# Retuned placement constants, weight loads moved to the sync queue, and adjusted start-up dependencies in the Restormer block's planned schedule

A Trainium2 kernel in Tile, reviewed for correctness before it was run.

## The reference

~~~python
import numpy as np
import jax
import jax.numpy as jnp
def _softmax(x, axis=-1):
    return jax.nn.softmax(x, axis=axis)
def _gelu(x):
    return jax.nn.gelu(x, approximate=True)
def _silu(x):
    return jax.nn.silu(x)
def _sigmoid(x):
    return jax.nn.sigmoid(x)
def _layernorm(x, axis=-1, eps=1e-5):
    m = jnp.mean(x, axis=axis, keepdims=True)
    v = jnp.var(x, axis=axis, keepdims=True)
    return (x - m) / jnp.sqrt(v + eps)
def _scatter_add(tgt, idx, src, axis=0):
    return tgt.at[idx].add(src)
def _segment_sum(src, seg, n):
    return jax.ops.segment_sum(src, seg, n)
kernel_name = 'mk_conv_seq_d1_conv_nchw128_649724'
def setup_inputs(seed: int = 0):
    np.random.seed(seed)
    _w = jnp.asarray
    def _rec_inputs():
        import jax
        import jax.numpy as jnp
        _gk = jax.random.key(seed)
        x = -0.0003482 + 1 * jax.random.normal(jax.random.fold_in(_gk, 1), (16, 128, 96, 96), jnp.float32)
        return x
    x = _rec_inputs()
    def _L0_conv_setup():
        import jax, jax.numpy as jnp
        import numpy as np
        from jax import lax
        B, C, H, W = (16, 128, 96, 96)
        HEADS = 8
        HEAD_DIM = C // HEADS
        HID = 4 * C
        EPS = 1e-05
        def _layernorm(x, w, b):
            mu = jnp.mean(x, axis=-1, keepdims=True)
            var = jnp.mean(jnp.square(x - mu), axis=-1, keepdims=True)
            return (x - mu) / jnp.sqrt(var + EPS) * w + b
        def _l2norm(x):
            n = jnp.sqrt(jnp.sum(jnp.square(x), axis=-1, keepdims=True))
            return x / jnp.maximum(n, 1e-12)
        def _attention(xn, wq, wk, wv, wp):
            b, h, w, c = xn.shape
            q = xn @ wq.T
            k = xn @ wk.T
            v = xn @ wv.T
            def split(t):
                return t.reshape(b, h * w, HEADS, HEAD_DIM).transpose(0, 2, 3, 1)
            q, k, v = (split(q), split(k), split(v))
            q = _l2norm(q)
            k = _l2norm(k)
            scale = HEAD_DIM ** (-0.5)
            attn = jnp.einsum('bhcn,bhdn->bhcd', q, k) * scale
            attn = jax.nn.softmax(attn, axis=-1)
            out = jnp.einsum('bhcd,bhdn->bhcn', attn, v)
            out = out.transpose(0, 3, 1, 2).reshape(b, h, w, c)
            return out @ wp.T
        def _ffn(xn_nchw, w_in, w_dw, w_out):
            h1 = jnp.einsum('bchw,oc->bohw', xn_nchw, w_in[:, :, 0, 0])
            h2 = lax.conv_general_dilated(h1, w_dw, window_strides=(1, 1), padding=((1, 1), (1, 1)), dimension_numbers=('NCHW', 'OIHW', 'NCHW'), feature_group_count=HID)
            h3 = jax.nn.gelu(h2, approximate=False)
            return jnp.einsum('bchw,oc->bohw', h3, w_out[:, :, 0, 0])
        key = jax.random.key(seed)
        ks = jax.random.split(key, 12)
        def lin(k, o, i):
            return (jax.random.normal(k, (o, i), jnp.float32) / np.sqrt(i)).astype(jnp.float32)
        return {'x': jax.random.normal(ks[0], (B, C, H, W), jnp.float32), 'ln1_w': jnp.ones((C,), jnp.float32), 'ln1_b': jnp.zeros((C,), jnp.float32), 'wq': lin(ks[1], C, C), 'wk': lin(ks[2], C, C), 'wv': lin(ks[3], C, C), 'wp': lin(ks[4], C, C), 'ln2_w': jnp.ones((C,), jnp.float32), 'ln2_b': jnp.zeros((C,), jnp.float32), 'w_in': (jax.random.normal(ks[5], (HID, C, 1, 1), jnp.float32) / np.sqrt(C)).astype(jnp.float32), 'w_dw': (jax.random.normal(ks[6], (HID, 1, 3, 3), jnp.float32) / 3.0).astype(jnp.float32), 'w_out': (jax.random.normal(ks[7], (C, HID, 1, 1), jnp.float32) / np.sqrt(HID)).astype(jnp.float32)}
    _L0_conv_all = _L0_conv_setup()
    _L0_conv_in = {k: v for k, v in _L0_conv_all.items() if k in ('ln1_w', 'ln1_b', 'wq', 'wk', 'wv', 'wp', 'ln2_w', 'ln2_b', 'w_in', 'w_dw', 'w_out', )}
    del _L0_conv_all
    return {
        "x": x,
        "L0_conv_ln1_w": _L0_conv_in["ln1_w"],
        "L0_conv_ln1_b": _L0_conv_in["ln1_b"],
        "L0_conv_wq": _L0_conv_in["wq"],
        "L0_conv_wk": _L0_conv_in["wk"],
        "L0_conv_wv": _L0_conv_in["wv"],
        "L0_conv_wp": _L0_conv_in["wp"],
        "L0_conv_ln2_w": _L0_conv_in["ln2_w"],
        "L0_conv_ln2_b": _L0_conv_in["ln2_b"],
        "L0_conv_w_in": _L0_conv_in["w_in"],
        "L0_conv_w_dw": _L0_conv_in["w_dw"],
        "L0_conv_w_out": _L0_conv_in["w_out"],
    }
def reference(x, L0_conv_ln1_w, L0_conv_ln1_b, L0_conv_wq, L0_conv_wk, L0_conv_wv, L0_conv_wp, L0_conv_ln2_w, L0_conv_ln2_b, L0_conv_w_in, L0_conv_w_dw, L0_conv_w_out):
    import jax
    import jax.numpy as jnp
    def _L0_conv_ref(x, ln1_w, ln1_b, wq, wk, wv, wp, ln2_w, ln2_b, w_in, w_dw, w_out):
        import jax, jax.numpy as jnp
        import numpy as np
        from jax import lax
        B, C, H, W = (16, 128, 96, 96)
        HEADS = 8
        HEAD_DIM = C // HEADS
        HID = 4 * C
        EPS = 1e-05
        def _layernorm(x, w, b):
            mu = jnp.mean(x, axis=-1, keepdims=True)
            var = jnp.mean(jnp.square(x - mu), axis=-1, keepdims=True)
            return (x - mu) / jnp.sqrt(var + EPS) * w + b
        def _l2norm(x):
            n = jnp.sqrt(jnp.sum(jnp.square(x), axis=-1, keepdims=True))
            return x / jnp.maximum(n, 1e-12)
        def _attention(xn, wq, wk, wv, wp):
            b, h, w, c = xn.shape
            q = xn @ wq.T
            k = xn @ wk.T
            v = xn @ wv.T
            def split(t):
                return t.reshape(b, h * w, HEADS, HEAD_DIM).transpose(0, 2, 3, 1)
            q, k, v = (split(q), split(k), split(v))
            q = _l2norm(q)
            k = _l2norm(k)
            scale = HEAD_DIM ** (-0.5)
            attn = jnp.einsum('bhcn,bhdn->bhcd', q, k) * scale
            attn = jax.nn.softmax(attn, axis=-1)
            out = jnp.einsum('bhcd,bhdn->bhcn', attn, v)
            out = out.transpose(0, 3, 1, 2).reshape(b, h, w, c)
            return out @ wp.T
        def _ffn(xn_nchw, w_in, w_dw, w_out):
            h1 = jnp.einsum('bchw,oc->bohw', xn_nchw, w_in[:, :, 0, 0])
            h2 = lax.conv_general_dilated(h1, w_dw, window_strides=(1, 1), padding=((1, 1), (1, 1)), dimension_numbers=('NCHW', 'OIHW', 'NCHW'), feature_group_count=HID)
            h3 = jax.nn.gelu(h2, approximate=False)
            return jnp.einsum('bchw,oc->bohw', h3, w_out[:, :, 0, 0])
        x_hwc = x.transpose(0, 2, 3, 1)
        xn1 = _layernorm(x_hwc, ln1_w, ln1_b)
        attn_out = _attention(xn1, wq, wk, wv, wp)
        x = x + attn_out.transpose(0, 3, 1, 2)
        x_hwc = x.transpose(0, 2, 3, 1)
        xn2 = _layernorm(x_hwc, ln2_w, ln2_b).transpose(0, 3, 1, 2)
        x = x + _ffn(xn2, w_in, w_dw, w_out)
        return x
    def _gn(v, G=32, eps=1e-5):
        B_, C_, H_, W_ = v.shape
        g = v.reshape(B_, G, C_ // G, H_, W_)
        m = jnp.mean(g, axis=(2, 3, 4), keepdims=True)
        s = jnp.var(g, axis=(2, 3, 4), keepdims=True)
        return ((g - m) / jnp.sqrt(s + eps)).reshape(v.shape)
    def _ln_c(v, eps=1e-6):
        m = jnp.mean(v, axis=1, keepdims=True)
        s = jnp.var(v, axis=1, keepdims=True)
        return (v - m) / jnp.sqrt(s + eps)
    def _ln_t(v, eps=1e-5):
        m = jnp.mean(v, axis=-1, keepdims=True)
        s = jnp.var(v, axis=-1, keepdims=True)
        return (v - m) / jnp.sqrt(s + eps)
    def _to_tokens(v):
        B_, C_, H_, W_ = v.shape
        return v.reshape(B_, C_, H_ * W_).transpose(0, 2, 1)
    def _from_tokens(t, like):
        B_, C_, H_, W_ = like.shape
        return t.transpose(0, 2, 1).reshape(B_, C_, H_, W_)
    x = _L0_conv_ref(x, L0_conv_ln1_w, L0_conv_ln1_b, L0_conv_wq, L0_conv_wk, L0_conv_wv, L0_conv_wp, L0_conv_ln2_w, L0_conv_ln2_b, L0_conv_w_in, L0_conv_w_dw, L0_conv_w_out)
    return x
~~~

## The kernel before

This version passed the check below.

Parts that the change does not touch are left out, as marked.

~~~python
import heapq
from contextlib import ExitStack
import concourse.bass as bass
import concourse.tile as tile
from concourse import mybir
from concourse.masks import make_block_diagonal, make_identity
from concourse._compat import with_exitstack
F32 = mybir.dt.float32
AF = mybir.ActivationFunctionType
ALU = mybir.AluOpType
AX = mybir.AxisListType
PSUM = bass.MemoryType.PSUM
HEADS = 8
EPS = 1e-5
UR = 4
BR = 12
PE_CHUNK = 3
PE_BANDS = (0,)
PE_OF = 2
PE_LAST = (0, 1, 2, 4, 5, 7)
TINY = 1e-20
UNIT_MIN = 1e-18
DMA_TAPS = (1, 2, 3)
THIRD, THIRD_OF, THIRD_CHUNK = (0, 1, 2), 3, 1
PART, Z_PARTS = 24, 6
QT, QB = 4, 1
H_BANKS = 4
X1_BUFS, XB_BUFS, PR_BUFS, H3_BUFS, ZT_BUFS = 2, 6, 5, 10, 3
IN_TURN = ("tr", "h3", "pr", "xb", "x1")
AT = dict(
    load_w=20.7, weights=-42.35, zeros=-138.3, load_a=-151.9, forth_a=0.1, stats_a=-36.15, variance_a=263.5,
    power_a=249.55, scaled_a=74.15, gram=2.55, back_a=-28.75, place_a=112.3, attention=-146.85, mix=-33.95,
    residual=283.8, mixed=-159.7, add_x=-437.65, forth_b=0.35, stats_b=-221.75, variance_b=76.3, power_b=-236.6,
    shift_b=-162.65, scaled_b=19.7, back_b=1.45, place_b=-30.7,
    halo=161.95, hidden=3.15, kept=-18.75, products=83.25, add_last=-139.85, tap=10.15,
    add_first=-120.05, gelu=196.55, conv=2.95, conv_gelu=9.4, out=6.5, add=-10, store=164.8, mix_0=-40.75,
    residual_0=378.9, mixed_0=-198.6, add_x_0=-364.75, gram_0=9.85, forth_a_0=-6.55, forth_b_0=2.65,
    stats_a_0=-99.05, stats_b_0=-205.9, scaled_a_0=-81.4, scaled_b_0=247.4, back_a_0=-172.15, back_b_0=-50.5,
    place_a_0=-98.9, place_b_0=-35, shift_b_0=-201.25, late=-145.5,
)
STEP = dict(scaled=0.3, hidden=0.1, products=0.5, tap=0.166, conv=1.6, conv_tap=0.03, out=0.8, out_part=0.05)
SLACK = 300
NORM1_END = 6.0
EARLY = 5
WAIT = dict(POOL=350, SP=1300, ACT=1300)
T_WEIGHTS = 12000
T_VARIANCE = 420
T_POWER = 1000
T_ADD, T_MOVE = 3060, 1640
class Plan:
    def __init__(self, **pools):
        self.free = {p: list(range(n)) for p, n in pools.items()}
        self.slot = {}
        self.ops, self.writer, self.readers, self.users = [], {}, {}, {}
        self.dma = 0.0
        self.two = 0.0
    def op(self, engine, ns, place, work, reads, writes, result, own=None, dma=0, two=False):
        k = len(self.ops)
        needs = {}
        for t in reads:
            if t in self.writer:
                needs[self.writer[t]] = True
        for t in writes:
            if t in self.writer:
# ... lines 65 to 78 left out
        needs.pop(k, None)
        self.ops.append((engine, ns, place, work, list(needs), new, result, own or result, dma, two))
    def order(self):
        ops, free = self.ops, self.free
# ... lines 83 to 116 left out
        def dispatch(engine, time):
            queue = queues[engine]
            while queue:
# ... lines 120 to 124 left out
                waiting.setdefault(lacks, []).append(k)
            else:
                return
            o = ops[k]
            starts[k] = time
            idle[engine] = False
            for t in o[5]:
                self.slot[t] = free[t[0]].pop(0)
                if t[0] in IN_TURN:
                    turn[t[0]].pop()
                    wake(t[0], time)
            ns, result, own = o[1], o[6], o[7]
            if o[8]:
                self.dma = max(time + ns + WAIT[engine], self.dma) + o[8]
                result = own = self.dma + result - time
            elif engine == "POOL":
                rest = self.two - time
                ns, result = (ns, result) if rest <= 0 else (rest + ns - 143, rest + result - 143)
                own = result
            if o[9]:
                self.two = time + ns + 35
            push(time + own, "own", k)
            push(time + ns, "idle", k)
            push(time + result, "done", k)
        def wake(pool, time):
# ... lines 150 to 157 left out
        while events:
            time, _, kind, what = heapq.heappop(events)
            if kind != "look":
                for f in followers[what] if kind != "idle" else ():
                    if (ops[f][0] == ops[what][0]) == (kind == "own"):
                        left[f] -= 1
# ... lines 164 to 180 left out
        self.end = max(starts)
        return [ops[k][3] for k in sorted(range(len(ops)), key=lambda k: (starts[k], k))]
@with_exitstack
def tile_restormer_block(
# ... lines 185 to 188 left out
    ln1_b: bass.AP,
    wq: bass.AP,
    wk: bass.AP,
    wv: bass.AP,
    wp: bass.AP,
    ln2_w: bass.AP,
    ln2_b: bass.AP,
    w_in: bass.AP,
    w_dw: bass.AP,
    w_out: bass.AP,
    out: bass.AP,
):
    nc = tc.nc
    B, C, H, W = x.shape
    P = 128
    HID = w_in.shape[0]
    NCH = HID // P
    NB, NU, UPB = H // BR, H // UR, BR // UR
    UT = UR * W
    TPU = UT // P
    TPB = BR * W // P
    NTOK = H * W
    WP = W + 1
    UPP, PARTS = PART // UR, H // PART
    D = C // HEADS
    assert PE_CHUNK == NCH - 1 and BR * W >= 8 * P and QT % 2 == 0 and NU * TPU % (QB * QT) == 0 and C == P and UT % P == 0 and H % PART == 0 and PART % BR == 0 and NCH == 4
    xv = x.rearrange("b c h w -> b c (h w)")
    ov = out.rearrange("b c h w -> b c (h w)")
    const = ctx.enter_context(tc.tile_pool(name="const", bufs=1))
    xpool = ctx.enter_context(tc.tile_pool(name="xpool", bufs=XB_BUFS))
    x1pool = ctx.enter_context(tc.tile_pool(name="x1pool", bufs=X1_BUFS))
    p_tr = ctx.enter_context(tc.tile_pool(name="p_tr", bufs=2, space=PSUM))
    p_bk = ctx.enter_context(tc.tile_pool(name="p_bk", bufs=1, space=PSUM))
    p_h = ctx.enter_context(tc.tile_pool(name="p_h", bufs=1, space=PSUM))
    p_g = ctx.enter_context(tc.tile_pool(name="p_g", bufs=1, space=PSUM))
    xbs, x1s = {}, {}
    banks = [p_h.tile([P, 4 * P], F32, name=f"h_{k}") for k in range(H_BANKS)]
    ident = const.tile([P, P], F32, name="ident")
    make_identity(nc, ident)
    blocks = const.tile([P, P], F32, name="blocks")
    make_block_diagonal(nc, blocks, D)
    ones = const.tile([P, 1], F32, name="ones")
    nc.gpsimd.memset(ones, 1.0)
    mhalf = const.tile([P, QB * QT], F32, name="mhalf")
    nc.gpsimd.memset(mhalf, -0.5)
    def column(v, name):
        t = const.tile([P, 1], F32, name=name)
        nc.scalar.dma_start(out=t, in_=v.rearrange("(c o) -> c o", o=1))
        return t
    w1, b1 = column(ln1_w, "w1"), column(ln1_b, "b1")
    w2, b2 = column(ln2_w, "w2"), column(ln2_b, "b2")
    wv_sb = const.tile([P, P], F32, name="wv_sb")
    nc.scalar.dma_start(out=wv_sb, in_=wv)
    dw = const.tile([P, NCH, 9], F32, name="dw")
    ratio = const.tile([P, NCH, 9], F32, name="ratio")
    unit = const.tile([P, NCH], F32, name="unit")
    per_unit = const.tile([P, NCH], F32, name="per_unit")
    nc.scalar.dma_start(out=dw, in_=w_dw.rearrange("(n p) o kh kw -> p n (o kh kw)", p=P))
    wvb = const.tile([P, 1], F32, name="wvb")
    ccol = const.tile([P, 2, 2], F32, name="ccol")
    ncq = const.tile([1, P], F32, name="ncq")
    none = const.tile([P, 1], F32, name="none")
    wqkT = const.tile([P, 2 * P], F32, name="wqkT")
    cqk = const.tile([1, 2 * P], F32, name="cqk")
    wpT = const.tile([P, P], F32, name="wpT")
    winT = const.tile([P, NCH, P], F32, name="winT")
    woutT = const.tile([P, NCH, P], F32, name="woutT")
    comp = const.tile([P, 9, P], F32, name="comp")
    pad = ctx.enter_context(tc.tile_pool(name="pad", bufs=1))
    xns = [pad.tile([P, (PART + 2) * WP + 2], F32, name=f"xn{k}") for k in range(Z_PARTS)]
    small = ctx.enter_context(tc.tile_pool(name="small", bufs=4))
    att = ctx.enter_context(tc.tile_pool(name="att", bufs=1))
    keep = ctx.enter_context(tc.tile_pool(name="keep", bufs=2))
    h1p = ctx.enter_context(tc.tile_pool(name="h1p", bufs=1))
    prp = ctx.enter_context(tc.tile_pool(name="prp", bufs=PR_BUFS))
    h3p = ctx.enter_context(tc.tile_pool(name="h3p", bufs=H3_BUFS))
    h1s = [h1p.tile([P, (BR + 2) * WP + 2], F32, name=f"h1_{n}") for n in range(NCH)]
    zT_bufs = [h1p.tile([P, QT, P + 1], F32, name=f"zT_{k}") for k in range(ZT_BUFS)]
    def window(t, r, n, dx=0):
        return t[:, r * WP + dx : (r + n) * WP + dx].rearrange("p (r w) -> p r w", w=WP)[:, :, :W]
    def part_of(i, r):
        return (i * PARTS + r // PART) % Z_PARTS, r % PART
    def interior(i, u):
        k, r = part_of(i, u * UR)
        return window(xns[k], r + 1, UR, 1)
    def z_unit(i, u):
        k, r = part_of(i, u * UR)
        return ("z", k, r // UR)
    def rows(t):
        return t.rearrange("p (r w) -> p r w", w=W)
    def x_unit(of, i, u):
        b, s = divmod(u, UPB)
        return of[i, b][:, s * UT : (s + 1) * UT]
    grams, mats, h3s, staged = {}, {}, {}, {}
    plan = Plan(
        tr=2, bk=1, h=H_BANKS, g=1, batch=4, zT=ZT_BUFS, x1=X1_BUFS, xb=XB_BUFS, pr=PR_BUFS, h3=H3_BUFS
    )
    op = plan.op
    def at(kind, place, i=1):
        return place + AT[kind if i else kind + "_0"]
    def bank(key, n=4 * P):
        return banks[plan.slot["h", key]][:, :n]
    def z_units(k, r0, r1):
        return [("z", k, u) for u in range((r0 + UR - 1) // UR - 1, (r1 - 2) // UR + 1)]
    def t_mm(n):
        return 2 * max(110, 0.84 * n)
    def t_dve(n):
        return 100 + 1.067 * n
    def t_act(n, scalars=0):
        return 95 + 93 * scalars + 0.832 * n
    def t_copy(n):
        return 40 + 0.832 * n
    def pe(ns, p, f, r, w):
        op("PE", ns, p, f, r, w, ns + 200 + SLACK, ns)
    def dve(ns, p, f, r, w, two=False):
        op("DVE", ns, p, f, r, w, ns + 120 + SLACK, ns + 120, two=two)
    def add(p, f, r, w):
        op("POOL", 950, p, f, r, w, 1400 + SLACK, dma=T_ADD)
    def move(p, f, r, w, ns):
        op("SP", 60, p, f, r, w, 900 + SLACK, dma=ns)
    def act(ns, p, f, r, w):
        op("ACT", ns, p, f, r, w, ns + 150 + SLACK, ns + 150)
    def zeros(p):
        def around(t, r):
            nc.gpsimd.memset(t[:, : r * WP].rearrange("p (r w) -> p r w", w=WP)[:, :, :1], 0.0)
            nc.gpsimd.memset(t[:, r * WP :], 0.0)
        for t in zT_bufs:
            op("POOL", 300, at("zeros", p - 1), lambda t=t: nc.gpsimd.memset(t[:, :, P:], 1.0), [], [("w", "ones")], 500)
        for t, r in [(t, PART + 2) for t in xns[:PARTS]] + [(t, BR + 2) for t in h1s] + [(t, PART + 2) for t in xns[PARTS:]]:
            op("POOL", 1000, at("zeros", p), lambda t=t, r=r: around(t, r), [], [("w", "in")], 1200)
    def ends(p, i):
        for r, at_, u in ((0, 0, -1), (H - 1, PART + 1, UPP)):
            k = part_of(i, r)[0]
            row = window(xns[k], at_, 1, 1)
            op("POOL", 400, at("zeros", p), lambda row=row: nc.gpsimd.memset(row, 0.0), [], [("z", k, u)], 600)
    def weights(p):
        mine = [("h3", ("weights", k)) for k in range(2)]
        v, names = staged, iter(range(99))
        def loads():
            a, b = (h3p.tile([P, BR * W], F32, tag="h3", name=f"weights_{k}") for k in range(2))
            v["win"] = a[:, :HID].rearrange("p (n c) -> p n c", c=P)
            v["wout"], v["wp"] = a[:, HID : 2 * HID], a[:, 2 * HID : 2 * HID + P]
            v["wqk"], v["wqkT"] = b[:, : 2 * P], b[:, 2 * P : 4 * P]
            v["wt"] = b[:, 4 * P : 8 * P].rearrange("p (t c) -> p t c", c=P)
            v["centre"], v["w1centre"], v["wvT"] = b[:, 8 * P : 9 * P], b[:, :P], b[:, P : 2 * P]
            nc.scalar.dma_start(out=v["wqk"][:, :P], in_=wq)
            nc.scalar.dma_start(out=v["wqk"][:, P:], in_=wk)
            nc.scalar.dma_start(out=v["wp"], in_=wp)
            nc.scalar.dma_start(out=v["win"], in_=w_in.rearrange("(n p) c kh kw -> p n (c kh kw)", p=P))
            nc.scalar.dma_start(out=v["wout"], in_=w_out.rearrange("c j kh kw -> c (j kh kw)"))
        def transposed(kind, parts, kept, gives):
            key = ("weights", next(names))
            h = ("h", key)
            d = {}
            def forth():
                d["pt"] = bank(key)
                for k, part in enumerate(parts()):
                    nc.tensor.transpose(d["pt"][:, k * P : (k + 1) * P], part, ident)
            pe(440, at(kind, p), forth, mine, [h])
            dve(700, at(kind, p), lambda: kept(d["pt"]), [h], [("w", g) for g in gives] + mine[1:])
        def keep_qkp(pt):
            nc.vector.tensor_copy(v["wqkT"], pt[:, : 2 * P])
            nc.vector.tensor_scalar(wqkT, pt[:, : 2 * P], w1, None, ALU.mult)
            nc.vector.tensor_copy(wpT, pt[:, 2 * P : 3 * P])
            nc.vector.tensor_copy(v["wvT"], pt[:, 3 * P :])
            nc.vector.tensor_scalar(v["centre"], ident, -1.0 / C, None, ALU.add)
            nc.vector.tensor_scalar(v["w1centre"], v["centre"], w1, None, ALU.mult)
        def centred():
            pc = v["pc2"] = bank(("weights", "centred"))
            nc.tensor.matmul(pc[:, : 2 * P], lhsT=v["centre"], rhs=wqkT, start=True, stop=True)
            nc.tensor.matmul(pc[:, 2 * P : 3 * P], lhsT=v["wvT"], rhs=v["w1centre"], start=True, stop=True)
# ... lines 360 to 371 left out
        def biases():
            v["pc"] = bank(("weights", "biases"))[:1, : 2 * P]
            nc.tensor.matmul(v["pc"], lhsT=b1, rhs=v["wqkT"], start=True, stop=True)
        def comp_parts(ts):
            for t in ts:
                nc.vector.tensor_scalar(
                    v["wt"][:, t % 4, :], v["win"][:, PE_CHUNK, :], dw[:, PE_CHUNK, t : t + 1], None, ALU.mult
                )
        def shifts():
            nc.vector.tensor_tensor(none, w2, w2, ALU.mult)
            nc.vector.tensor_scalar(none, none, TINY * TINY, TINY, ALU.is_lt, ALU.mult)
            nc.vector.tensor_add(w2, w2, none)
            nc.vector.reciprocal(none, w2)
            nc.vector.tensor_mul(b2, b2, none)
        def units():
            w0 = dw[:, :, 0]
            nc.vector.tensor_scalar(unit, w0, -1.0, None, ALU.mult)
            nc.vector.tensor_tensor(unit, unit, w0, ALU.max)
            nc.vector.tensor_scalar(unit, unit, UNIT_MIN, 3 * UNIT_MIN, ALU.is_lt, ALU.mult)
            nc.vector.tensor_add(unit, unit, w0)
            nc.vector.reciprocal(per_unit, unit)
            for n in range(NCH):
                nc.vector.tensor_scalar(ratio[:, n, :], dw[:, n, :], per_unit[:, n : n + 1], None, ALU.mult)
        def unit_parts():
            for n in range(NCH):
                nc.vector.tensor_scalar(v["wt"][:, n, :], v["win"][:, n, :], unit[:, n : n + 1], None, ALU.mult)
        op("ACT", 400, at("load_w", p), loads, [], mine, T_WEIGHTS, dma=2 * T_MOVE)
        dve(1400, at("weights", p), units, [], [("w", "in")])
        dve(400, at("weights", p), shifts, [], [("w", "in"), ("w", "conv"), ("w", "shift")])
        transposed(
            "weights", lambda: [v["wqk"][:, :P], v["wqk"][:, P:], v["wp"], wv_sb], keep_qkp, ["qk"]
        )
        pe(440, at("weights", p), biases, [("w", "qk"), mine[1]], [("h", ("weights", "biases"))])
        dve(400, at("weights", p), lambda: nc.vector.tensor_copy(cqk, v["pc"]), [("h", ("weights", "biases"))], [("w", "qk")])
        pc = ("h", ("weights", "centred"))
        pe(1000, at("weights", p), centred, [("w", "qk"), mine[1]], [pc])
        dve(800, at("weights", p), keep_centred, [pc], [("w", "qk")])
        dve(700, at("late", p), unit_parts, [mine[0], ("w", "in")], [mine[1]])
        transposed(
            "late",
            lambda: [v["wt"][:, n, :] for n in range(NCH)],
            lambda pt: nc.vector.tensor_scalar(winT.rearrange("p n c -> p (n c)"), pt, w2, None, ALU.mult), ["in"],
        )
        transposed(
            "late",
            lambda: [v["wout"][:, n * P : (n + 1) * P] for n in range(NCH)],
            lambda pt: nc.vector.tensor_copy(woutT.rearrange("p n c -> p (n c)"), pt), ["out"],
        )
        for t0 in (0, 4, 8):
            ts = range(t0, min(t0 + 4, 9))
            dve(170 * len(ts), at("late", p), lambda ts=ts: comp_parts(ts), [mine[0]], [mine[1]])
            transposed(
            "late",
                lambda ts=ts: [v["wt"][:, t % 4, :] for t in ts],
                lambda pt, ts=ts: nc.vector.tensor_scalar(
                    comp[:, ts[0] : ts[-1] + 1, :].rearrange("p t c -> p (t c)"), pt[:, : len(ts) * P],
                    w2, None, ALU.mult,
                ), ["conv"],
            )
    def x_key(i, b, second):
        return "xb" if second or i == 0 and b < XB_BUFS else "x1"
    def x_band(i, b):
        return xv[i, :, b * BR * W : (b + 1) * BR * W]
    def load(p, i, b):
        key = x_key(i, b, False)
        def go():
            pool, of = (xpool, xbs) if key == "xb" else (x1pool, x1s)
            of[i, b] = pool.tile([P, BR * W], F32, tag="x", name=f"x_{i}_{b}")
            nc.sync.dma_start(out=of[i, b], in_=x_band(i, b))
        move(p, go, [], [(key, (i, b), s) for s in range(UPB)], T_MOVE)
    def norm(i, second, place_of):
        name = f"{'b' if second else 'a'}{i}"
        ab = "_b" if second else "_a"
        zTs = {}
        def xtok(u):
            return (x_key(i, u // UPB, second), (i, u // UPB), u % UPB)
        def x2(s, u):
            d = {}
            b = u // UPB
            loaded = x_key(i, b, False) == "xb"
            def mix():
                pm = d["pm"] = bank((name, u), UT)
                nc.tensor.matmul(rows(pm), lhsT=mats[i][0], rhs=interior(i, u), start=True, stop=True)
                if (i, b) not in xbs:
                    xbs[i, b] = xpool.tile([P, BR * W], F32, tag="x", name=f"x2_{i}_{b}")
            def residual():
                xt = x_unit(xbs, i, u)
                nc.vector.scalar_tensor_tensor(xt, d["pm"], mats[i][1], xt, ALU.add, ALU.add)
            def mixed():
                nc.scalar.activation(x_unit(xbs, i, u), d["pm"], AF.Identity, bias=mats[i][1])
            def add_x():
                nc.gpsimd.dma_start(out=xbs[i, b], in_=x_band(i, b), accum_op=ALU.add)
            pm = ("h", (name, u))
            ins = [z_unit(i, u), ("m", i)]
            if loaded:
                pe(t_mm(UT), at("mix", s, i), mix, [*ins, xtok(u)], [pm])
                dve(t_dve(UT), at("residual", s, i), residual, [pm], [xtok(u)])
                return
            pe(t_mm(UT), at("mix", s, i), mix, ins, [pm, xtok(u)])
            act(t_act(UT, 1) - 43, at("mixed", s, i), mixed, [pm], [xtok(u)])
            if u % UPB == UPB - 1:
                xb = [xtok(b * UPB + k) for k in range(UPB)]
                add(at("add_x", s, i), add_x, [], xb)
        def pixels(s, m):
            d = {}
            qs = range(m * QB, (m + 1) * QB)
            early = i == 0 and (not second or m < EARLY)
            key_ = "h" if early else "tr"
            by_dve = QT // 2 if early else 0
            apart = i == 0 and not second
            def forth(q):
                if early:
                    d["pT", q] = bank((name, q)).rearrange("p (t c) -> p t c", c=P)
                else:
                    d["pT", q] = p_tr.tile([P, QT, P], F32, tag="tr", name=f"pT_{name}_{q}")
                for k in range(QT):
                    b, j = divmod(q * QT + k, TPB)
                    xt = (xbs if x_key(i, b, second) == "xb" else x1s)[i, b]
                    nc.tensor.transpose(d["pT", q][:, k, :], xt[:, j * P : (j + 1) * P], ident)
            def stats(j):
                if j == 0:
                    d["st"] = small.tile([P, QB * QT // 2, 6], F32, tag="st", name=f"st_{name}_{m}")
# ... lines 494 to 497 left out
            def variance():
                d["mv"] = d["st"].rearrange("p j (t v) -> p (j t) v", v=3)
                ve = d["ve"] = small.tile([P, QB * QT], F32, tag="ve", name=f"ve_{name}_{m}")
                nc.gpsimd.tensor_scalar(ve, d["mv"][:, :, 2], 1.0 / C, EPS, ALU.mult, ALU.add)
            def power():
                rstd = d["rstd"] = small.tile([P, QB * QT], F32, tag="rstd", name=f"rstd_{name}_{m}")
                nc.gpsimd.tensor_tensor(rstd, d["ve"], mhalf, ALU.pow)
            def shift():
                nb = d["nb"] = small.tile([P, QB * QT], F32, tag="nb", name=f"nb_{name}_{m}")
                nc.vector.scalar_tensor_tensor(nb, d["mv"][:, :, 1], -1.0, d["rstd"], ALU.mult, ALU.mult)
            def zT(q):
# ... lines 509 to 514 left out
                t = h3p.tile([P, BR * W], F32, tag="h3", name=f"zT_{two[0]}")
# ... lines 516 to 519 left out
            def also_scaled(q):
                for k in range(by_dve):
                    t = (q - qs[0]) * QT + k
                    if not second:
                        nc.vector.tensor_scalar(
                            zT(q)[:, k, :P], d["pT", q][:, k, :], d["rstd"][:, t : t + 1], None, ALU.mult
# ... lines 526 to 531 left out
            def scaled(q):
                for k in range(by_dve, QT):
                    t = (q - qs[0]) * QT + k
                    if not second:
                        nc.scalar.activation(
                            zT(q)[:, k, :P], d["pT", q][:, k, :], AF.Copy, scale=d["rstd"][:, t : t + 1]
# ... lines 538 to 543 left out
            def gram(q):
                if q == 0:
                    grams[i] = p_g.tile([P, 4 * P], F32, tag="g", name=f"g_{i}")
# ... lines 547 to 553 left out
            for q, tr in zip(qs, trs):
                units = {t // TPU: None for t in range(q * QT, (q + 1) * QT)}
                pe(110 * QT, at("forth" + ab, s, i), lambda q=q: forth(q), [xtok(u) for u in units], [tr])
            for j in range(QB * QT // 2):
                dve(341, at("stats" + ab, s, i), lambda j=j: stats(j), [trs[2 * j // QT]], [bt])
            op("POOL", T_VARIANCE, at("variance" + ab, s), variance, [], [bt], T_VARIANCE + 33 + SLACK)
            op("POOL", T_POWER, at("power" + ab, s), power, [], [bt], T_POWER + 33 + SLACK)
            if second:
                dve(80, at("shift" + ab, s, i), shift, [], [bt])
            for h, (q, tr) in enumerate(zip(qs, trs)):
                zt, sh = zt_of(q), s + STEP["scaled"] * h
                if by_dve:
                    if apart and q % 2 == 0:
                        both = [(*zt_of(k), j) for k in (q, q + 1) for j in range(2)]
                        op("POOL", 200, at("zeros", sh), lambda q=q: zT(q), [], both, 300)
                    dve(by_dve * 240, at("scaled" + ab, sh, i), lambda q=q: also_scaled(q), [tr, bt], [(*zt, 0)])
                act((QT - by_dve) * (343 if second else 250), at("scaled" + ab, sh, i), lambda q=q: scaled(q), [tr, bt], [(*zt, 1)])
                if not second:
                    pe(QT * 220, at("gram", sh, i), lambda q=q: gram(q), [(*zt, 0), (*zt, 1), ("w", "ones")], [("g", i)])
        def zt_of(q):
            return ("h3", ("zT", q // 2), q % 2) if i == 0 and not second else ("zT", (name, q))
        def channels(s, u):
            d = {}
            def back():
                d["pB"] = p_bk.tile([P, UT], F32, tag="bk", name=f"pB_{name}_{u}")
                for j in range(TPU):
                    q, k = divmod(u * TPU + j, QT)
                    nc.tensor.transpose(d["pB"][:, j * P : (j + 1) * P], zTs[q][:, k, :P], ident)
            def place():
                if second:
                    nc.scalar.activation(interior(i, u), rows(d["pB"]), AF.Identity, bias=b2)
                else:
                    nc.scalar.copy(interior(i, u), rows(d["pB"]))
            def place_row(k, r, row):
                to = window(xns[k], r, 1, 1)
                nc.scalar.activation(to, rows(d["pB"])[:, row : row + 1, :], AF.Identity, bias=b2)
            copies = []
            if second and u % UPP == 0 and u > 0:
                copies.append((part_of(i, u * UR - 1)[0], PART + 1, 0, UPP))
            if second and u % UPP == UPP - 1 and u < NU - 1:
                copies.append((part_of(i, (u + 1) * UR)[0], 0, UR - 1, -1))
            pb = ("bk", (name, u))
            quads = {(u * TPU + j) // QT: None for j in range(TPU)}
            pe(110 * TPU, at("back" + ab, s, i), back, [(*zt_of(q), k) for q in quads for k in range(2)], [pb])
            act(t_act(UT, 1) - 43 if second else t_copy(UT), at("place" + ab, s, i), place, [pb, ("w", "shift")], [z_unit(i, u)])
            for k, r, row, of in copies:
                act(225, at("place" + ab, s, i), lambda k=k, r=r, row=row: place_row(k, r, row), [pb, ("w", "shift")], [("z", k, of)])
        for u in range(0, NU if not second else 0, UPB):
            load(at("load_a", place_of(u * TPU)), i, u // UPB)
        if second:
            for u in range(NU):
                x2(place_of(u * TPU), u)
        u = 0
        for m in range(NU * TPU // (QB * QT)):
            pixels(place_of(m * QB * QT), m)
            while u < NU and (u + 1) * TPU <= (m + 1) * QB * QT:
                channels(place_of(u * TPU), u)
                u += 1
    def attention(s, i):
        places_of = dict(kq="ma", em="ma", y="ma", gs="mb", e="mb", a="mb")
        columns = dict(ps_u=0, ps_r=256, ps_c=256, ps_n=384, ps_kq=0, ps_qk=128, ps_y=256, ps_m=0, ps_d=384)
        v = {}
        apart = i == 0
        mine = [("h", ("attention", i)) if apart else ("g", i), ("m", i)]
        def sb(shape, tag, pool=att):
            v[tag] = pool.tile(shape, F32, tag=places_of.get(tag, tag), name=f"{tag}_{i}")
            return v[tag]
        def ps(shape, tag):
            c = columns[tag]
            v[tag] = (bank(("attention", i)) if apart else grams[i])[: shape[0], c : c + shape[1]]
            return v[tag]
        def step(engine, ns, also=(), reads=(), writes=mine):
            def add(f):
                op(engine, ns, s, f, [("w", "qk"), *reads], [*writes, *also], ns + 200 + SLACK)
            return add
        wide = [("x1", ("attention", i), k) for k in range(2)]
        @step("ACT", 200, [("g", i)])
        def _():
            nc.scalar.copy(sb([P, P + 1], "gs"), grams[i][:, : P + 1])
            v["gsb"], v["s"] = v["gs"][:, :P], v["gs"][:, P:]
        @step("PE", 760)
        def _():
# ... lines 636 to 638 left out
            nc.tensor.matmul(v["ps_k"], lhsT=v["s"], rhs=wqkT[:, P:], start=True, stop=True)
        @step("DVE", 210, wide, mine, [])
        def _():
            t = v["wide"] = x1pool.tile([P, BR * W], F32, tag="x", name=f"wide_{i}")
# ... lines 643 to 645 left out
            nc.vector.tensor_add(v["sqn"], v["ps_r"][:, :P], ncq)
        @step("ACT", 300, wide[1:], mine, [])
        def _():
            nc.scalar.copy(v["uk"], v["ps_u"][:, P:])
            nc.scalar.copy(v["sk"], v["ps_k"])
        @step("DVE", 350, wide[:1], mine, [])
        def _():
            nc.vector.tensor_mul(v["prod"], v["ps_u"], wqkT)
        @step("PE", 1100, wide)
        def _():
            pn, pc = ps([P, 2], "ps_n"), ps([P, 2], "ps_c")
            for z in range(2):
                zs = slice(z * P, (z + 1) * P)
                nc.tensor.matmul(pc[:, z : z + 1], lhsT=wqkT[:, zs], rhs=v["s"], start=True, stop=True)
                nc.tensor.matmul(pn[:, z : z + 1], lhsT=v["prod"][:, zs], rhs=ones, start=True, stop=True)
            kq = ps([P, P], "ps_kq")
            nc.tensor.matmul(kq, lhsT=v["uk"], rhs=wqkT[:, :P], start=True, stop=False)
# ... lines 663 to 685 left out
        def _():
            em = sb([P, P], "em")
            nc.vector.tensor_mul(em, v["e"], blocks)
            nc.vector.tensor_reduce(sb([P, 1], "den"), em, AX.X, ALU.add)
            nc.vector.reciprocal(sb([P, 1], "rden"), v["den"])
            nc.vector.tensor_scalar(sb([P, P], "a"), em, v["rden"], None, ALU.mult)
# ... lines 692 to 695 left out
        def _():
            nc.scalar.copy(sb([P, P], "y"), v["ps_y"])
        @step("PE", 300)
        def _():
# ... lines 700 to 702 left out
        def _():
            nc.scalar.copy(sb([P, P], "mwT", keep), v["ps_m"])
            nc.scalar.copy(sb([P, 1], "d", keep), v["ps_d"])
            mats[i] = v["mwT"], v["d"]
    def h3_of(g, n):
        if (g, n) not in h3s:
            h3s[g, n] = h3p.tile([P, BR, W], F32, tag="h3", name=f"h3_{g}_{n}")
        return h3s[g, n]
    def conv_job(j, g, n):
# ... lines 712 to 718 left out
        h1_ = h1s[n]
        step = 4 if from_halo else 5
        chunks = [(k, min(k + step, BR + 2)) for k in range(2 if from_halo else 0, BR + 2, step)]
        def halo():
            nc.scalar.copy(window(h1_, 0, 2, 1), window(h1_, BR, 2, 1))
        def hidden(r, e):
            ph = d["ph", r] = bank((jn, r), (e - r) * W)
            nc.tensor.matmul(
                rows(ph), lhsT=winT[:, n, :], rhs=window(xn, r0 + r, e - r, 1), start=True, stop=True
            )
        def kept(r, e):
            nc.scalar.copy(window(h1_, r, e - r, 1), rows(d.pop(("ph", r))))
        def shifted(t):
            dy, dx = divmod(t, 3)
            return window(h1_, dy, BR, dx)
        def product(t):
            to = d["pr", t] = prp.tile([P, BR, W], F32, tag="pr", name=f"pr_{g}_{n}_{t}")
            nc.scalar.activation(to, shifted(t), AF.Copy, scale=ratio[:, n, t : t + 1])
        def tap(t):
            h3 = h3_of(g, n)
            onto = shifted(0) if t == left[0] else h3
            nc.vector.scalar_tensor_tensor(h3, shifted(t), ratio[:, n, t : t + 1], onto, ALU.mult, ALU.add)
        def add_products(t):
            to = d["pr", DMA_TAPS[0]] if t != DMA_TAPS[0] else h3_of(g, n)
            nc.gpsimd.dma_start(out=to, in_=d["pr", t], accum_op=ALU.add)
        def gelu(s0, s1):
            h3 = h3_of(g, n)[:, s0 * UR : s1 * UR, :]
            nc.scalar.activation(h3, h3, AF.Gelu)
        last = j == len(jobs) - 1
        third = n == THIRD_CHUNK and g % THIRD_OF in THIRD
        dma_taps = () if last else DMA_TAPS[: 3 if third else 2]
        left = [t for t in range(1, 9) if t not in dma_taps]
        h1 = [("h1", n, k) for k in range(4)]
        h3 = [("h3", jn, s) for s in range(UPB)]
        for k, (r, e) in enumerate(chunks):
            ph = ("h", (jn, r))
            jk, zs = j + STEP["hidden"] * k, z_units(kz, r0 + r, r0 + e)
            to = h1[k + 1 : k + 2] if r else h1[:2]
            pe(t_mm((e - r) * W), at("hidden", jk), lambda r=r, e=e: hidden(r, e), [*zs, ("w", "in")], [ph])
            act(t_copy((e - r) * W), at("kept", jk), lambda r=r, e=e: kept(r, e), [ph], to)
        for k, t in enumerate(dma_taps):
            jk = j + STEP["products"] * k
            act(t_act(BR * W, 1), at("products", jk), lambda t=t: product(t), h1, [("pr", (jn, t))])
        pr = [("pr", (jn, t)) for t in dma_taps]
        for k, t in enumerate(dma_taps[1:]):
            add(at("add_last", j), lambda t=t: add_products(t), [pr[1 + k]], [pr[0]])
        for k, t in enumerate(left):
            dve(t_dve(BR * W), at("tap", j + STEP["tap"] * k), lambda t=t: tap(t), h1, h3, True)
# ... lines 767 to 773 left out
    def by_matmuls(p, g, s):
# ... lines 775 to 779 left out
        def product(t):
# ... lines 781 to 786 left out
            )
        def gelu():
            nc.scalar.activation(h3_of(g, PE_CHUNK)[:, s * UR : (s + 1) * UR, :], d["pc"], AF.Gelu)
        for t in range(9):
# ... lines 791 to 794 left out
    def ffn_out(p, g, s):
# ... lines 796 to 806 left out
        def add_here():
            xt = x_unit(xbs, i, s + b * UPB)
            nc.vector.tensor_add(xt, d["po"], xt)
        def store(k, n):
            at_ = slice(b * BR * W + k * UT, b * BR * W + (k + n) * UT)
            nc.sync.dma_start(out=ov[i, :, at_], in_=xbs[i, b][:, k * UT : (k + n) * UT])
# ... lines 813 to 824 left out
    NG = B * NB
# ... lines 826 to 854 left out
_INS = ['x', 'L0_conv_ln1_w', 'L0_conv_ln1_b', 'L0_conv_wq', 'L0_conv_wk', 'L0_conv_wv', 'L0_conv_wp',
        'L0_conv_ln2_w', 'L0_conv_ln2_b', 'L0_conv_w_in', 'L0_conv_w_dw', 'L0_conv_w_out']
def kernel(**inputs):
# ... lines 858 to 864 left out
    for name in _INS:
        a = _np.ascontiguousarray(inputs[name])
        arrays[f"in_{name}_dram"] = a
        args.append(nc.dram_tensor(f"in_{name}_dram", a.shape, _mybir.dt.from_np(a.dtype), kind="ExternalInput").ap())
    args.append(nc.dram_tensor("out_0_dram", inputs["x"].shape, _mybir.dt.float32, kind="ExternalOutput").ap())
# ... lines 870 to 874 left out
~~~

## The change

The change shortens the kernel's start-up. Weight matrices are loaded through the sync queue instead of the scalar queue, so ScalarE is free sooner, and a small scalar copy right after the constant loads brings up the activation path early. The planner is told that `units` and `shifts` run after the weight loads, that the first input load is slow, and that the first norm's placement does not need the shifted bias. The table `AT` is retuned for this new cost picture.

~~~diff
--- before.py
+++ after.py
@@ -27,24 +27,24 @@
 H_BANKS = 4
 X1_BUFS, XB_BUFS, PR_BUFS, H3_BUFS, ZT_BUFS = 2, 6, 5, 10, 3
 IN_TURN = ("tr", "h3", "pr", "xb", "x1")
 AT = dict(
-    load_w=20.7, weights=-42.35, zeros=-138.3, load_a=-151.9, forth_a=0.1, stats_a=-36.15, variance_a=263.5,
-    power_a=249.55, scaled_a=74.15, gram=2.55, back_a=-28.75, place_a=112.3, attention=-146.85, mix=-33.95,
-    residual=283.8, mixed=-159.7, add_x=-437.65, forth_b=0.35, stats_b=-221.75, variance_b=76.3, power_b=-236.6,
-    shift_b=-162.65, scaled_b=19.7, back_b=1.45, place_b=-30.7,
-    halo=161.95, hidden=3.15, kept=-18.75, products=83.25, add_last=-139.85, tap=10.15,
-    add_first=-120.05, gelu=196.55, conv=2.95, conv_gelu=9.4, out=6.5, add=-10, store=164.8, mix_0=-40.75,
-    residual_0=378.9, mixed_0=-198.6, add_x_0=-364.75, gram_0=9.85, forth_a_0=-6.55, forth_b_0=2.65,
-    stats_a_0=-99.05, stats_b_0=-205.9, scaled_a_0=-81.4, scaled_b_0=247.4, back_a_0=-172.15, back_b_0=-50.5,
-    place_a_0=-98.9, place_b_0=-35, shift_b_0=-201.25, late=-145.5,
+    load_w=-39, weights=12.75, zeros=-72.35, load_a=-156.5, forth_a=-13.25, stats_a=-23.3, variance_a=370.2,
+    power_a=306.6, scaled_a=93.75, gram=3.25, back_a=-105.4, place_a=123.4, attention=-155.55, mix=-10.3,
+    residual=325.7, mixed=-108.6, add_x=-437.65, forth_b=-11.3, stats_b=-266.25, variance_b=98.05,
+    power_b=-240.35, shift_b=-159.1, scaled_b=34.25, back_b=4, place_b=-59.05, halo=199, hidden=4.05,
+    kept=-78.15, products=49.75, add_last=-80.25, tap=5.85, add_first=-171.3, gelu=199.1, conv=3.95,
+    conv_gelu=5.8, out=7.5, add=0.2, store=172.45, mix_0=-96.55, residual_0=493.6, mixed_0=-256.75,
+    add_x_0=-385.8, gram_0=32.95, forth_a_0=-152.25, forth_b_0=-14, stats_a_0=-217.8, stats_b_0=-171.1,
+    scaled_a_0=-66.55, scaled_b_0=306.85, back_a_0=-126.1, back_b_0=-85.25, place_a_0=-151.1, place_b_0=-39.55,
+    shift_b_0=-173.7, late=8.9,
 )
 STEP = dict(scaled=0.3, hidden=0.1, products=0.5, tap=0.166, conv=1.6, conv_tap=0.03, out=0.8, out_part=0.05)
 SLACK = 300
 NORM1_END = 6.0
 EARLY = 5
 WAIT = dict(POOL=350, SP=1300, ACT=1300)
-T_WEIGHTS = 12000
+T_START = 2300
 T_VARIANCE = 420
 T_POWER = 1000
 T_ADD, T_MOVE = 3060, 1640
 class Plan:
@@ -243,12 +243,13 @@
     ratio = const.tile([P, NCH, 9], F32, name="ratio")
     unit = const.tile([P, NCH], F32, name="unit")
     per_unit = const.tile([P, NCH], F32, name="per_unit")
     nc.scalar.dma_start(out=dw, in_=w_dw.rearrange("(n p) o kh kw -> p n (o kh kw)", p=P))
+    none = const.tile([P, 1], F32, name="none")
+    nc.scalar.copy(none, ones)
     wvb = const.tile([P, 1], F32, name="wvb")
     ccol = const.tile([P, 2, 2], F32, name="ccol")
     ncq = const.tile([1, P], F32, name="ncq")
-    none = const.tile([P, 1], F32, name="none")
     wqkT = const.tile([P, 2 * P], F32, name="wqkT")
     cqk = const.tile([1, 2 * P], F32, name="cqk")
     wpT = const.tile([P, P], F32, name="wpT")
     winT = const.tile([P, NCH, P], F32, name="winT")
@@ -303,10 +304,10 @@
     def dve(ns, p, f, r, w, two=False):
         op("DVE", ns, p, f, r, w, ns + 120 + SLACK, ns + 120, two=two)
     def add(p, f, r, w):
         op("POOL", 950, p, f, r, w, 1400 + SLACK, dma=T_ADD)
-    def move(p, f, r, w, ns):
-        op("SP", 60, p, f, r, w, 900 + SLACK, dma=ns)
+    def move(p, f, r, w, ns, first=0):
+        op("SP", 60 + first, p, f, r, w, 900 + SLACK, dma=ns)
     def act(ns, p, f, r, w):
         op("ACT", ns, p, f, r, w, ns + 150 + SLACK, ns + 150)
     def zeros(p):
         def around(t, r):
@@ -330,13 +331,13 @@
             v["wout"], v["wp"] = a[:, HID : 2 * HID], a[:, 2 * HID : 2 * HID + P]
             v["wqk"], v["wqkT"] = b[:, : 2 * P], b[:, 2 * P : 4 * P]
             v["wt"] = b[:, 4 * P : 8 * P].rearrange("p (t c) -> p t c", c=P)
             v["centre"], v["w1centre"], v["wvT"] = b[:, 8 * P : 9 * P], b[:, :P], b[:, P : 2 * P]
-            nc.scalar.dma_start(out=v["wqk"][:, :P], in_=wq)
-            nc.scalar.dma_start(out=v["wqk"][:, P:], in_=wk)
-            nc.scalar.dma_start(out=v["wp"], in_=wp)
-            nc.scalar.dma_start(out=v["win"], in_=w_in.rearrange("(n p) c kh kw -> p n (c kh kw)", p=P))
-            nc.scalar.dma_start(out=v["wout"], in_=w_out.rearrange("c j kh kw -> c (j kh kw)"))
+            nc.sync.dma_start(out=v["wqk"][:, :P], in_=wq)
+            nc.sync.dma_start(out=v["wqk"][:, P:], in_=wk)
+            nc.sync.dma_start(out=v["wp"], in_=wp)
+            nc.sync.dma_start(out=v["win"], in_=w_in.rearrange("(n p) c kh kw -> p n (c kh kw)", p=P))
+            nc.sync.dma_start(out=v["wout"], in_=w_out.rearrange("c j kh kw -> c (j kh kw)"))
         def transposed(kind, parts, kept, gives):
             key = ("weights", next(names))
             h = ("h", key)
             d = {}
@@ -394,11 +395,11 @@
                 nc.vector.tensor_scalar(ratio[:, n, :], dw[:, n, :], per_unit[:, n : n + 1], None, ALU.mult)
         def unit_parts():
             for n in range(NCH):
                 nc.vector.tensor_scalar(v["wt"][:, n, :], v["win"][:, n, :], unit[:, n : n + 1], None, ALU.mult)
-        op("ACT", 400, at("load_w", p), loads, [], mine, T_WEIGHTS, dma=2 * T_MOVE)
-        dve(1400, at("weights", p), units, [], [("w", "in")])
-        dve(400, at("weights", p), shifts, [], [("w", "in"), ("w", "conv"), ("w", "shift")])
+        op("SP", 60, at("load_w", p), loads, [], mine, 2500, dma=2 * T_MOVE)
+        dve(1400, at("weights", p), units, mine[:1], [("w", "in")])
+        dve(400, at("weights", p), shifts, mine[:1], [("w", "in"), ("w", "conv"), ("w", "shift")])
         transposed(
             "weights", lambda: [v["wqk"][:, :P], v["wqk"][:, P:], v["wp"], wv_sb], keep_qkp, ["qk"]
         )
         pe(440, at("weights", p), biases, [("w", "qk"), mine[1]], [("h", ("weights", "biases"))])
@@ -437,9 +438,9 @@
         def go():
             pool, of = (xpool, xbs) if key == "xb" else (x1pool, x1s)
             of[i, b] = pool.tile([P, BR * W], F32, tag="x", name=f"x_{i}_{b}")
             nc.sync.dma_start(out=of[i, b], in_=x_band(i, b))
-        move(p, go, [], [(key, (i, b), s) for s in range(UPB)], T_MOVE)
+        move(p, go, [], [(key, (i, b), s) for s in range(UPB)], T_MOVE, 0 if i or b else T_START)
     def norm(i, second, place_of):
         name = f"{'b' if second else 'a'}{i}"
         ab = "_b" if second else "_a"
         zTs = {}
@@ -594,9 +595,9 @@
                 copies.append((part_of(i, (u + 1) * UR)[0], 0, UR - 1, -1))
             pb = ("bk", (name, u))
             quads = {(u * TPU + j) // QT: None for j in range(TPU)}
             pe(110 * TPU, at("back" + ab, s, i), back, [(*zt_of(q), k) for q in quads for k in range(2)], [pb])
-            act(t_act(UT, 1) - 43 if second else t_copy(UT), at("place" + ab, s, i), place, [pb, ("w", "shift")], [z_unit(i, u)])
+            act(t_act(UT, 1) - 43 if second else t_copy(UT), at("place" + ab, s, i), place, [pb, ("w", "shift")] if second else [pb], [z_unit(i, u)])
             for k, r, row, of in copies:
                 act(225, at("place" + ab, s, i), lambda k=k, r=r, row=row: place_row(k, r, row), [pb, ("w", "shift")], [("z", k, of)])
         for u in range(0, NU if not second else 0, UPB):
             load(at("load_a", place_of(u * TPU)), i, u // UPB)
~~~

## The check

The check is the build for the chip, then a run in the instruction-level simulator with its race detector on. The run must end, and the outputs must be finite and agree with the reference within bounds. The ways it can end:

A. it passes
B. a data race: two accesses to the same memory (SBUF, PSUM or DRAM) that nothing orders, a PSUM bank conflict among them
C. a semaphore race: a wait that different increments can meet, or an increment or clear that is not ordered with a wait and can change what the wait sees
D. deadlock or hang: instructions wait on each other for ever, whether the build finds the cycle, the simulator stops, or the run times out
E. NaN or inf turns up in an output or on the way
F. wrong values: finite, but they differ from the reference by more than the check allows
G. a read of memory that was never written or still holds another tile's data, or an access out of bounds
H. the build refuses the kernel: no space, an operand or instruction that the hardware rules do not allow, or a check of the builder such as low-precision accumulation
I. the chip stops the program with an error

## The review, before the run

The kernel builds a list of ops and lets `Plan.order` sort them by planned start. It then emits them under Tile, which derives semaphores from the emitted order. So `AT`, `T_START` and the ns figures cannot by themselves create an unsynchronised access. They can do harm in two ways: a reader emitted before its writer because a plan edge is missing, or a cycle over slots.

**Removed edge.** First-norm `place` no longer reads `("w", "shift")`. Its body is `nc.scalar.copy(interior(i, u), rows(d["pB"]))`, which uses neither `b2` nor `w2`. The second norm uses `bias=b2` and keeps the edge, and so do the `place_row` copies. `interior` starts at column 1 of each `WP = 97` row. The `zeros` memsets touch column 0 and the two-element tail, so those writes are disjoint in either order.

**Added edges.** `units` and `shifts` now read `mine[:1]`, so they follow the loads. Nothing the loads wait for leads back to them, as follows. Image 0's first norm has 72 token tiles, which is 18 quads and 9 `h3` tiles. The weights need 2 more, and `H3_BUFS` is 10. If the weights come last in turn they must wait for one zT tile. That tile is freed by `gram` (needs `("w", "ones")`) and `back`. `back` needs the single `bk` slot, which `place` frees. With the old shift edge this would close as load, zT, `back`, `bk`, `place`, `shifts`, load. The same change removes that edge, so the chain is open. If the weights come first in turn, zT tiles recycle through the same path.

**Sync queue order.** Input loads, stores and weight loads now share SP. A weight load that waits for an `h3` slot could hold back an input load behind it. In the plan it starts only after the old tile's users are done, so the inputs they needed are already emitted. The emitted order is itself a legal order.

**`x1` turn.** The gap from `load_a` to `attention` falls from 5.05 to 0.95, with 2 buffers. The last band of image i must come before `wide` of image i, and that holds as long as `attention` sits at or after the end of the norm. If two bands of image i+1 came first, 3 zT slots hold quads 0 to 2 and cover the first band's 9 tiles. That band is released and `wide` gets its slot. This place deserves the least trust, because the exact places are in lines not shown.

**`none`.** It is now allocated earlier and written by `nc.scalar.copy(none, ones)`, after the memset of `ones`. `shifts` overwrites it on VectorE before reading it. Tile orders the two writes. The size is unchanged, so SBUF use is unchanged.

**Weight DMAs.** Same five shapes, same F32 dtype, no cast, no accumulate. SP and ACT are both hardware descriptor queues (Trainium skill, "DMA: Bandwidth & Descriptors"), so the move is legal. The tiles in `loads` are first written in the same order as before. Readers go through `mine`.

**Late weights.** `late` goes from -145.5 to 8.9. `hidden` reads `("w", "in")`; the kept copies give `"in"`, `"out"` and `"conv"`; the staging area `wt` is serialised by `mine[1]`. `ratio` is written under `("w", "in")`, and `tap` and `product` follow `hidden` through `kept` and `h1`.

**Zero padding.** By place number alone, `zeros` at -72.35 is still ahead of `variance_a` and `power_a` on Pool. The memsets chain on `("w", "in")`, so `hidden` and the taps follow them.

**PSUM.** Gram accumulation stays in order through writes of `("g", i)`. Weight and attention matmuls serialise on their bank keys. Bank reuse follows `plan.slot`, and Tile sees the same tiles. No new group shares a bank.

**Names and numerics.** The only visible use of `T_WEIGHTS` is replaced. `move` has a default for `first`. No formula changes; the DMA accumulations keep their token chains.

Chances: A 0.88, B 0.015, C 0.005, D 0.045, E 0.01, F 0.015, G 0.015, H 0.01, I 0.005.

Forecast: A

## The result

The version passed the check. It also gave the right result on a Trainium2 chip.

## Which parts matter

Each of these was run through the same check:

- the change without its part at lines 31 to 39 (from `load_w=20.7, weights=-42.35, zeros=-138.3, load_a=-151.9, forth_a=0.1,`) of the kernel before: passed the check

## Why

The order of instructions comes from `Plan.order`, which returns `[ops[k][3] for k in sorted(range(len(ops)), key=lambda k: (starts[k], k))]`. Tile then derives the semaphores from the accesses in that order. The retuned numbers can move work, but they cannot remove a wait. What could break is a missing edge in the plan, or a cycle over its slots.

**The table.** The change without the new `AT` passed. The version with it also passed. The new edges and the queue move therefore work under both sets of places, and neither table is needed to make the other edits legal.

**Edges around `shifts`.** `shifts` gained `mine[:1]`, so it follows `loads`. `loads` takes two `h3` slots out of `H3_BUFS` = 10. Image 0's first norm has 24 × 3 = 72 token tiles, hence 18 quads and 9 `h3` tiles, so 9 + 2 exceeds 10.

Suppose the nine zT tiles come first in the planner's turn and the weight tiles later. Then `loads` waits for a zT tile, which is held until `back` has read it. `back` needs the one `bk` slot, which `place` frees. Had the first norm's `place` kept `("w", "shift")`, it would wait for `shifts`, and `shifts` for `loads`, closing a cycle in the plan.

The line `[pb, ("w", "shift")] if second else [pb]` opens it. It is sound because that branch runs `nc.scalar.copy(interior(i, u), rows(d["pB"]))`, which reads neither `b2` nor `w2`. Keeping the edge is the slip to fear; it was not run.

**Second norm.** `place` and `place_row` read `bias=b2` and keep the edge. Dropping it there could emit the read before `nc.vector.tensor_mul(b2, b2, none)`. With these inputs `ln2_b` is zero, so the value would be zero either way and the comparison would not show it (not run).

**Weight loads on the sync queue.** Every printed reader of the loaded weights is tied to `mine`: the transposes through `pe(440, at(kind, p), forth, mine, [h])`, and `unit_parts` and `comp_parts` through `mine[0]`. The shapes and dtypes are unchanged, with no cast, accumulate or transpose, so the hardware queue accepts them. A reader planned before `loads` would fail while the kernel is built, because its entry in `v`, such as `v["wqk"]`, would not yet exist.

**`none`.** `nc.scalar.copy(none, ones)` follows `nc.gpsimd.memset(ones, 1.0)`. In `shifts` the first use is `nc.vector.tensor_tensor(none, w2, w2, ALU.mult)`, which overwrites it whole. The two writes are on different engines and touch the same tile, so Tile orders them. No later code needs the copied 1.0.

**`x1` turn.** The gap from `load_a` to `attention` falls from 5.05 to 0.95, with two `x1` slots. The run without the table has the old gap and the full version the new one. Both passed.

**Zero padding.** `interior` writes columns from 1 on. The memsets in `around` write column 0 of each row and the tail, so a `place` emitted before them does not overlap them.

**Not settled.** No run leaves out a single edge, so nothing shows which edges are needed. The turn order and the value passed as `p` stand in lines left out, so the cycle above is conditional.

## On a chip

The version also gave the right result on a Trainium2 chip, so for these inputs the chip agrees with the simulator; whether the start-up became faster is not shown. The Trainium skill ("DMA: Bandwidth & Descriptors") says that transfers on one queue need not finish in the order in which they start, so the weight and input loads now sharing sync must still be waited for by their semaphores; Tile emits those waits where a reader's engine has not yet seen the load finish.

## The review in hindsight

The forecast was right. A key step was to read the removed and the added edge together: "The same change removes that edge, so the chain is open." The count behind it, nine zT tiles plus two weight tiles against ten slots, holds.

The review named the `x1` turn as the place of least trust. The full version, and the change without the new table, cover both gaps it compared, and both passed.

One thing was left unsaid. It rested the second norm on "The second norm uses `bias=b2` and keeps the edge". That is true and was the right check; it did not add that `ln2_b` is zero and `ln2_w` one in `setup_inputs`. The comparison could therefore not have exposed a lost `shift` edge with these inputs; reading the code closes that point.

## What to carry to other kernels

When a planner's dependency list changes, read each removed edge against what the closure really touches, and each added edge against the slots its source must take. Count the tiles that compete for a pool: one edge more can close a loop through a single-slot buffer. Check which of the test's inputs are zeros or ones, since an ordering slip on such an operand can leave the output unchanged.
